# A change to a kernel

A Trainium2 kernel in raw Bass. Each change is traced through the code before it is run; then its result is given, and at the end why.

## The inputs

The reference program's inputs, by name, type and shape:

~~~text
L0_attn_a_x: float32 [16, 512, 128]
L0_attn_a_w_in: float32 [384, 128]
L0_attn_a_b_in: float32 [384]
L0_attn_a_w_out: float32 [128, 128]
L0_attn_a_b_out: float32 [128]
L0_attn_b_Wqkv: float32 [384, 128]
L0_attn_b_Wo: float32 [128, 128]
L0_attn_b_log_xi: float32 [16]
L0_attn_b_pi_gate_logit: float32 [16]
L0_attn_b_e_gate_logit: float32 [16]
L0_ffn_gate_w: float32 [16, 128]
L0_ffn_Wg: float32 [16, 256, 128]
L0_ffn_Wu: float32 [16, 256, 128]
L0_ffn_Wd: float32 [16, 128, 256]
L0_ffn_Ws_g: float32 [256, 128]
L0_ffn_Ws_u: float32 [256, 128]
L0_ffn_Ws_d: float32 [128, 256]
~~~

## The kernel

This version passes the check below. Parts that the changes do not touch are left out, as marked.

~~~python
from contextlib import ExitStack
import math
import numpy as np
import concourse.bass as bass
from concourse import mybir
F32 = mybir.dt.float32
BF16 = mybir.dt.bfloat16
U32 = mybir.dt.uint32
I32 = mybir.dt.int32
ALU = mybir.AluOpType
ACT = mybir.ActivationFunctionType
AX = mybir.AxisListType
P = 128
B, N, D = 16, 512, 128
H, DH = 16, 8
T = N // P
E, FE, CAP = 16, 256, 64
FJ = FE // P
EPS = 1e-5
MASKED = -1.0e30
STRIDE_A, SEG_A = 4, 64
SLOT = 64
DECAY_AT, MAX_AT = 6 * DH, 6 * DH + 3
ROWS1, ROWS2 = MAX_AT, MAX_AT + 3
ANGLE_STEPS = (15, 22)
POSITIONS = 1 + DH // 2
POOL_SETUP = {True: 26, False: 24}
SCALE = 1.0 / math.sqrt(DH)
def need(eng, sem, value):
    if isinstance(value, int) and value <= 0:
        return
    eng.wait_ge(sem, value)
def need_apart(eng, sem, value, least):
    if isinstance(value, int):
        return need(eng, sem, value)
    at = eng.to_reg(value)
    eng.wait_ge(sem, least)
    eng.wait_ge(sem, at)
class Count:
    def __init__(self, sem, per_turn):
        self.sem, self.per_turn = sem, per_turn
    def turn(self, i):
        self.base, self.n = self.per_turn * i, 0
    def add(self, ins):
        ins.then_inc(self.sem, 1)
        self.n += 1
    def wait(self, eng):
        eng.wait_ge(self.sem, self.base + self.n)
    def wait_apart(self, eng):
        need_apart(eng, self.sem, self.base + self.n, self.n)
    def end(self, what):
        assert self.n == self.per_turn, (what, self.n, self.per_turn)
def live(m, count):
    return not isinstance(m, int) or 0 <= m < count
def pipeline(eng, body, count, peel, drain):
    for n in range(peel):
        body(n, n % 2, n // 2)
    with eng.Fori(peel // 2, count // 2) as j:
        body(2 * j, 0, j)
        body(2 * j + 1, 1, j)
    for n in range(count, count + drain):
        body(n, n % 2, n // 2)
def moe_block(nc, tag, src, dst, xn_dram, gate_w, w_exp, w_sh, wd_sh):
    UNITS = 2 * FJ
    ROUNDS = CAP // 8
    EARLY = 2
    AHEAD = 6
    PAIRS = B // 2
    HALF = B // 2
    xn_rows = xn_dram.rearrange("b n d -> (b n) d")
    dst_rows = dst.rearrange("b n d -> (b n) d")
    with ExitStack() as ctx:
        def sb(name, shape, dt=F32):
            return ctx.enter_context(nc.sbuf_tensor(f"{tag}_{name}", shape, dt))
        def sem(name):
            return ctx.enter_context(nc.semaphore(f"{tag}_{name}"))
        ps = ctx.enter_context(nc.psum_tensor(f"{tag}_ps", [P, 8, 512], F32))
# ... lines 78 to 98 left out
        rows = sb("rows", [P, 2, N])
# ... lines 100 to 113 left out
        pool_setup = sem("pool_setup")
# ... lines 115 to 154 left out
        def wait_h(eng, n, j):
            if isinstance(n, int) and n < EARLY:
                need(eng, h_early, FJ * n + j + 1 if n >= 0 else 0)
            else:
                eng.wait_ge(h_ready, FJ * (n - EARLY) + j + 1)
        def wait_y(eng, n):
            if isinstance(n, int) and n < EARLY:
                need(eng, y_early, n + 1)
            else:
                eng.wait_ge(y_ready, n - EARLY + 1)
        def beside(eng, step):
            step(HALF, EARLY, 0)
            step(HALF + 1, EARLY + 1, 1)
            with eng.Fori(1, HALF // 2 - 1) as j:
                step(2 * j + HALF, 2 * j + EARLY, 0)
                step(2 * j + HALF + 1, 2 * j + EARLY + 1, 1)
            step(B - 2, EARLY + HALF - 2, 0)
            step(B - 1, EARLY + HALF - 1, 1)
        @block.sync
        def _(sp):
            def load_x(b, s):
                sp.dma_start(xr[:, bass.ds(b * T, T), :],
                             src[b].rearrange("(t p) d -> p t d", p=P)).then_inc(x_loaded[s], 16)
# ... lines 178 to 182 left out
            def store_xn(n, s):
                sp.wait_ge(xn_ready, n + 1)
                sp.dma_start(xn_dram[n].rearrange("(t p) d -> p t d", p=P), xn[:, s, :, :])\
                    .then_inc(xn_stored[s], 16)
            def norm_step(n, s, half):
                if live(n + 2, B):
                    sp.wait_ge(x_loaded[s], 16 * (half + 1))
                    load_x(n + 2, s)
                store_xn(n, s)
            norm_step(0, 0, 0)
            norm_step(1, 1, 0)
            with sp.Fori(1, HALF // 2) as j:
                norm_step(2 * j, 0, j)
                norm_step(2 * j + 1, 1, j)
            def expert_load(n, s, half):
                need(sp, e_down, n - 1)
                sp.dma_start(wexp[:, s, :], w_exp[n]).then_inc(w_loaded[s], 16)
            def load_again(n, s):
                need(sp, turned_again, n - 1)
                sp.dma_start(xn_again[:, s, :, :], xn_dram[n].rearrange("(t p) d -> p t d", p=P))\
                    .then_inc(xn_back[s], 16)
            def store_y(m, ms):
                wait_y(sp, m)
                sp.dma_start(dst[m].rearrange("(t p) d -> p t d", p=P), y[:, ms, :, :]).then_inc(y_stored[ms], 16)
            def beside_step(n, q, s):
                if not isinstance(n, int) or n + 2 < B:
                    sp.wait_ge(x_loaded[s], 8 * (n - s) + 16)
                    load_x(n + 2, s)
                load_again(q + 2, s)
                if not isinstance(n, int) or n > HALF:
                    store_xn(n - 1, 1 - s)
                if not isinstance(n, int) or q > EARLY:
                    store_y(q - 1, 1 - s)
# ... lines 216 to 234 left out
        @block.gpsimd
        def _(pool):
            nc.gpsimd.memset(ident[:], 0.0).then_inc(pool_setup, 1)
            nc.gpsimd.memset(expo[:], -0.5).then_inc(pool_setup, 1)
            nc.gpsimd.iota(roff_i[:], [[0, 1]], base=0, channel_multiplier=1).then_inc(pool_setup, 1)
            pool.wait_ge(pool_setup, 3)
            nc.gpsimd.affine_select(out=ident[:], in_=ident[:], compare_op=ALU.not_equal, fill=1.0, base=0,
                                    pattern=[[-1, P]], channel_multiplier=1).then_inc(pool_setup, 1)
            def rstd_step(n, s, half):
                if live(n, B):
                    pool.wait_ge(var_ready, n + 1)
                    nc.gpsimd.tensor_tensor(rstd[:, s, :], ve[:, s, :], expo[:], ALU.pow).then_inc(rstd_ready, 1)
            pipeline(pool, rstd_step, HALF, 2, 0)
            for n in range(EARLY + 1):
                for j in range(FJ):
                    if n < EARLY:
                        if j == 0:
                            need(pool, down_done, n - 1)
                        pool.wait_ge(gelu_done, FJ * n + j + 1)
                        nc.gpsimd.tensor_tensor(hT[:, n % 2, j, 0:512], gel[:, j, :], up[:, j, :], ALU.mult)\
                            .then_inc(h_early, 1)
                    if j == 0 and n > 0:
                        pool.wait_ge(y_copied, n)
                        y_m = y[:, (n - 1) % 2, :, :]
                        nc.gpsimd.tensor_tensor(y_m, y_m, xr[:, (n - 1) * T:n * T, :], ALU.add).then_inc(y_early, 1)
            def indices(e, k):
                return bass.IndirectOffsetOnAxis(ap=tokens[:, e * PAIRS + k:e * PAIRS + k + 1], axis=0)
            def gather(e, k):
                g = k // (PAIRS // 2)
                if k % (PAIRS // 2) == 0:
                    need(pool, gathered[g][e % 2], 16 * PAIRS // 2 * (e // 2))
                written = xn_rows[0:(g + 1) * HALF * N, :]
                nc.gpsimd.indirect_dma_start(xg[:, e, k, :], None, written, indices(e, k))\
                    .then_inc(gathered[g][e % 2], 16)
            pool.wait_ge(tokens_ready, 1)
            for s in range(2):
                pool.wait_ge(xn_stored[s], 16 * HALF // 2)
            first_half = [(e, k) for e in range(E) for k in range(PAIRS // 2)]
            for n in range(HALF, B):
# ... lines 274 to 276 left out
            for e, k in first_half[5 * HALF:]:
                gather(e, k)
            pool.wait_ge(tokens_ready, 2)
            for s in range(2):
                pool.wait_ge(xn_stored[s], 16 * B // 2)
            for e in range(AHEAD):
                for k in range(PAIRS // 2, PAIRS):
                    gather(e, k)
            for s in range(2):
                pool.wait_ge(y_stored[s], 16 * B // 2)
            for e in range(E):
                for k in range(PAIRS):
                    g = k // (PAIRS // 2)
                    if k % (PAIRS // 2) == 0:
                        pool.wait_ge(eo_ready, 2 * e + g + 1)
                        need(pool, scattered[g], 16 * PAIRS // 2 * e)
                    nc.gpsimd.indirect_dma_start(dst_rows, indices(e, k), eo[:, e % 2, k, :], None,
# ... lines 294 to 298 left out
        def _(act):
            def copy_xnT(n, s, bank):
                act.wait_ge(turned, n + 1)
                need(act, logits_done, n - 1)
                nc.scalar.activation(xnT[:, s, :], ps[:, bank, :], ACT.Copy).then_inc(xnT_ready, 1)
            def copy_logits(m, bank):
                act.wait_ge(logits_done, m + 1)
                nc.scalar.activation(lg[:, bass.ds(m * T, T), :],
                                     ps[:, bank, 0:T * E].rearrange("p (t e) -> p t e", e=E), ACT.Copy)\
                    .then_inc(logits_read, 1)
            def norm_step(n, s, half):
                if live(n, HALF):
                    copy_xnT(n, s, s)
                if live(n - 1, HALF):
                    copy_logits(n - 1, 3 - s)
            def exp_half(g):
                act.wait_ge(shifted, g + 1)
                part = lg[:, g * HALF * T:(g + 1) * HALF * T, :]
                nc.scalar.activation(part, part, ACT.Exp).then_inc(exped, 1)
            def copy_again(n, s):
                act.wait_ge(turned_again, n + 1)
                need(act, gu_done, FJ * (n - 1))
                nc.scalar.activation(againT[:, s, :], ps[:, 0, :], ACT.Copy).then_inc(again_ready, 1)
            def copy_y(m):
                act.wait_ge(down_done, m + 1)
                need(act, y_stored[m % 2], 16 * (m // 2))
                nc.scalar.activation(y[:, m % 2, :, :], ps[:, 6, :].rearrange("p (t d) -> p t d", d=D), ACT.Copy)\
                    .then_inc(y_copied, 1)
            def shared_step(n, s, early, stop=False):
                for j in range(FJ):
                    act.wait_ge(gu_done, FJ * n + j + 1)
                    wait_h(act, n - 1, j)
                    last = nc.scalar.activation(gel[:, j, :], ps[:, 2 + 2 * j, :], ACT.Gelu)
                    if early:
                        last = nc.scalar.activation(up[:, j, :], ps[:, 3 + 2 * j, :], ACT.Copy)
                    last.then_inc(gelu_done, 1)
                    if j == 0 and not stop:
                        copy_again(n + 1, 1 - s)
                    if j == 0 and early and n > 0:
                        copy_y(n - 1)
            def beside_step(n, q, s):
                shared_step(q, s, False)
                if not isinstance(n, int) or n > HALF:
                    copy_xnT(n - 1, 1 - s, 1)
                if not isinstance(n, int) or n > HALF + 1:
                    copy_logits(n - 2, 7)
# ... lines 345 to 359 left out
            def copy_gathered(n, s):
                act.wait_ge(e_turned, n + 1)
                need(act, e_gu, UNITS * (n - 1))
                nc.scalar.activation(xgT[:, s, :].rearrange("p (a c) -> p a c", a=2), ps[:, 0:2, :], ACT.Copy)\
                    .then_inc(xgT_ready, 1)
            def expert_step(n, s, last_expert=False):
                for u in range(UNITS):
                    act.wait_ge(e_gu, UNITS * n + u + 1)
                    if isinstance(n, int) and n == 0 and u < 2:
                        wait_h(act, B - 1, FJ - 1)
                    else:
                        act.wait_ge(e_h, UNITS * n + u - 1)
                    nc.scalar.activation(gel[:, u % 2, :], ps[:, 2 + 2 * (u % 2), :], ACT.Gelu).then_inc(e_gelu, 1)
                    if u == UNITS - 2 and not last_expert:
                        copy_gathered(n + 1, 1 - s)
# ... lines 375 to 383 left out
        def _(pe):
            pe.wait_ge(pool_setup, 4)
            pe.wait_ge(consts_loaded, 48)
            def turn(n, s, bank):
                pe.wait_ge(xn_ready, n + 1)
                for t in range(T):
                    last = nc.tensor.transpose(ps[:, bank, t * P:(t + 1) * P], xn[:, s, t, :], ident[:])
                last.then_inc(turned, 1)
            def logits(m, ms, bank):
                pe.wait_ge(xnT_ready, m + 1)
                for t in range(T):
                    last = nc.tensor.matmul(ps[:, bank, t * E:(t + 1) * E], xnT[:, ms, t * P:(t + 1) * P],
                                            gw[:], start=True, stop=True)
                last.then_inc(logits_done, 1)
            def norm_step(n, s, half):
                if live(n, HALF):
                    need(pe, xnT_ready, n - 1)
                    turn(n, s, s)
                if live(n - 1, HALF):
                    need(pe, logits_read, n - 2)
                    logits(n - 1, 1 - s, 3 - s)
            def turn_beside(m, ms):
                pe.wait_ge(xnT_ready, m)
                turn(m, ms, 1)
            def logits_beside(m, ms):
                pe.wait_ge(logits_read, m)
                logits(m, ms, 7)
            def turn_rows(g):
                pe.wait_ge(probs_ready, g + 1)
                pe.wait_ge(logits_read, (g + 1) * HALF)
                for t in range(T):
                    last = nc.tensor.transpose(ps[:, 7, t * P:(t + 1) * P], pr[:, g, t, :], ident[:])
                last.then_inc(rows_turned, 1)
            def turn_top(g):
                pe.wait_ge(top_ready, g + 1)
                nc.tensor.transpose(ps[:, 7, 0:P], topd[:, g, :, :].rearrange("p a c -> p (a c)"), ident[:])
                nc.tensor.transpose(ps[:, 7, P:2 * P], posd[:, g, :, :].rearrange("p a c -> p (a c)"), ident[:])\
                    .then_inc(top_turned, 1)
            def turn_again(n, s):
                pe.wait_ge(xn_back[s], 8 * (n - s) + 16)
                need(pe, again_ready, n)
                for t in range(T):
                    last = nc.tensor.transpose(ps[:, 0, t * P:(t + 1) * P], xn_again[:, s, t, :], ident[:])
                last.then_inc(turned_again, 1)
            def down(m, ms):
                wait_h(pe, m, FJ - 1)
                wait_y(pe, m - 1)
                for t in range(T):
                    for j in range(FJ):
                        last = nc.tensor.matmul(ps[:, 6, t * D:(t + 1) * D], hT[:, ms, j, t * P:(t + 1) * P],
                                                wdsh[:, j, :], start=(j == 0), stop=(j == FJ - 1))
                last.then_inc(down_done, 1)
            def shared_step(n, s, start=False, stop=False):
                pe.wait_ge(again_ready, n + 1)
                for j in range(FJ):
# ... lines 439 to 448 left out
            def beside_step(n, q, s):
                shared_step(q, s, isinstance(n, int) and n == HALF)
                if not isinstance(n, int) or n > HALF:
                    turn_beside(n - 1, 1 - s)
                if not isinstance(n, int) or n > HALF + 1:
                    logits_beside(n - 2, s)
# ... lines 455 to 475 left out
            def turn_expert(n):
                for g in range(2):
                    pe.wait_ge(gathered[g][n % 2], 16 * PAIRS // 2 * (n // 2 + 1))
                if n == 0:
                    pe.wait_ge(xnT_ready, B)
                    pe.wait_ge(again_ready, B)
                need(pe, xgT_ready, n)
                for k in range(PAIRS):
                    last = nc.tensor.transpose(ps[:, k // 4, (k % 4) * P:(k % 4 + 1) * P], xg[:, n, k, :], ident[:])
                last.then_inc(e_turned, 1)
# ... lines 486 to 520 left out
        def _(dve):
            chain = Count(vchain, 2 * T)
            def measure(n, s):
                chain.turn(n)
                dve.wait_ge(x_loaded[s], 8 * (n - s) + 16)
                for t in range(T):
                    chain.add(nc.vector.bn_stats(stats[:, s, t, :], xr[:, bass.ds(n * T + t, 1), :]
                                                 .rearrange("p a d -> p (a d)")))
                chain.wait_apart(dve)
                for t in range(T):
                    chain.add(nc.vector.bn_aggr(mv[:, s, t, :], stats[:, s, t, :]))
                chain.wait(dve)
                nc.vector.tensor_scalar(ve[:, s, :], mv[:, s, :, 1], EPS, None, ALU.add).then_inc(var_ready, 1)
                chain.end("normalisation")
            def norm(m, ms):
                dve.wait_ge(rstd_ready, m + 1)
                need(dve, turned, m - 1)
                need(dve, xn_stored[ms], 8 * (m - ms))
                for t in range(T):
                    last = nc.vector.tensor_scalar(xn[:, ms, t, :], xr[:, bass.ds(m * T + t, 1), :]
                                                   .rearrange("p a d -> p (a d)"),
                                                   mv[:, ms, t, 0:1], rstd[:, ms, t:t + 1],
                                                   ALU.subtract, ALU.mult)
                last.then_inc(xn_ready, 1)
            def norm_step(n, s, half):
                if live(n, HALF):
                    measure(n, s)
                if live(n - 1, HALF):
                    norm(n - 1, 1 - s)
            at = [0]
            def link(ins):
                ins.then_inc(router_chain, 1)
                at[0] += 1
                dve.wait_ge(router_chain, at[0])
# ... lines 555 to 569 left out
            def take_rows(g):
                dve.wait_ge(rows_turned, g + 1)
                link(nc.vector.tensor_copy(rows[:, g, :], ps[:, 7, :]))
            def top_round(g, r):
                at8 = slice(8 * r, 8 * r + 8)
                link(nc.vector.max(top[:, g, at8], rows[:, g, :]))
                link(nc.vector.max_index(pos[:, g, at8], top[:, g, at8], rows[:, g, :]))
                if r < ROUNDS - 1:
                    link(nc.vector.match_replace(rows[:, g, :], top[:, g, at8], rows[:, g, :], -1.0))
# ... lines 579 to 593 left out
            def add_x(m, ms):
                dve.wait_ge(down_done, m + 1)
                dve.wait_ge(y_stored[ms], 8 * (m - ms))
                nc.vector.tensor_tensor(y[:, ms, :, :], ps[:, 6, :].rearrange("p (t d) -> p t d", d=D),
                                        xr[:, bass.ds(m * T, T), :], ALU.add).then_inc(y_ready, 1)
            def shared_step(n, s):
                dve.wait_ge(down_done, n - 1)
                for j in range(FJ):
                    dve.wait_ge(gelu_done, FJ * n + j + 1)
                    nc.vector.tensor_tensor(hT[:, s, j, 0:512], gel[:, j, :], ps[:, 3 + 2 * j, :], ALU.mult)\
                        .then_inc(h_ready, 1)
                    if j == 0 and not (isinstance(n, int) and n == EARLY):
                        add_x(n - 1, 1 - s)
# ... lines 607 to 617 left out
            def beside_step(n, q, s):
                measure(n, s)
                if not isinstance(n, int) or n > HALF:
                    norm(n - 1, 1 - s)
                shared_step(q, s)
# ... lines 623 to 635 left out
            def weigh(m, ms):
                dve.wait_ge(e_down, m + 1)
                for c in range(2):
                    if not isinstance(m, int) or m >= 2:
                        dve.wait_ge(scattered[c], 16 * PAIRS // 2 * (m - 1))
                    nc.vector.tensor_tensor(
                        eo[:, ms, 4 * c:4 * c + 4, :], ps[:, 6 + c, :].rearrange("p (k d) -> p k d", d=D),
                        weight[:, bass.ds(m, 1), 4 * c:4 * c + 4].rearrange("p a k -> p (a k)")
                        .unsqueeze(2).to_broadcast([P, 4, D]), ALU.mult).then_inc(eo_ready, 1)
            def expert_step(n, s):
                need(dve, e_down, n - 1)
                for u in range(UNITS):
                    a, j = u // FJ, u % FJ
                    dve.wait_ge(e_gelu, UNITS * n + u + 1)
                    nc.vector.tensor_tensor(hT[:, s, j, a * 512:(a + 1) * 512], gel[:, u % 2, :],
                                            ps[:, 3 + 2 * (u % 2), :], ALU.mult).then_inc(e_h, 1)
                    if u == 0 and not (isinstance(n, int) and n == 0):
                        weigh(n - 1, 1 - s)
# ... lines 654 to 660 left out
    def __init__(self, i, odd, now, before, filled0, read0, first_slot, least=None):
        self.i, self.odd, self.now, self.before = i, odd, now, before
        self.filled0, self.read0, self.first_slot = filled0, read0, first_slot
        self.least = least or self
        self.uses = [u for u in now if u[1]]
        self.uses_before = [u for u in before if u[1]]
        self.at = {label: k for k, (label, _) in enumerate(self.uses)}
    def slot(self, label):
        return (self.first_slot + self.at[label]) % 3
    def filled(self, label):
        return self.filled0 + self.at[label] + 1
    def read(self, label):
        k = self.at[label]
        reader = self.uses[k][1]
        return reader, self.read0[reader] + sum(r == reader for _, r in self.uses[:k + 1])
    def read_before(self, label):
        k = [u[0] for u in self.uses_before].index(label)
        reader = self.uses_before[k][1]
        return reader, self.read0[reader] - sum(r == reader for _, r in self.uses_before[k + 1:])
    def freed(self, label):
        k = self.at[label] - 3
        if k >= 0:
            return self.read(self.uses[k][0])
        if len(self.uses_before) + k >= 0:
            return self.read_before(self.uses_before[k][0])
        return None
def attention_block(nc, tag, src, dst, turns, w_qkv, w_o, causal_tiles, bias=None, gates=None, keep=None):
    whole = causal_tiles
    SETS = H // 4
    WIDE = P // 4
    BANKS = ((0, 1, 2), (3,))
# ... lines 692 to 695 left out
    for half in range(2):
# ... lines 697 to 713 left out
    NG, NM = len(exp_groups), len(max_groups)
    GS = NG // SETS
    RING = 2 * GS
    max_half, exp_half = NM // 2, NG // 2
    split_at, turn_at = (9, 14) if whole else (4, 7)
    LEAD = 3
    def events(i):
        x, m, e, f = (0 <= i + d < turns for d in (2, 1, 0, -1))
        out = []
        def add(stage, *named):
            if stage:
                out.extend(named)
        def max_group(g):
            add(m and g < NM, (f"max{g}", "dve"))
# ... lines 728 to 738 left out
        for g in range(NG):
# ... lines 740 to 751 left out
            for s in range(SETS - 1):
                for k in range(T):
                    add(e and g == GS * (s + 1) + 1 + (k if whole else 0), (f"pv{s}{k}", None))
            for c in range(4):
                add(x and g == min(split_at + c, NG - 1), (f"split{c}", None))
# ... lines 757 to 762 left out
    def counts(i):
        uses = [r for _, r in events(i) if r]
        return {"filled": len(uses), **{r: uses.count(r) for r in ("act", "dve")}}
    def step_of(i):
        before = [counts(j) for j in range(-2, i)]
        total = {key: sum(c[key] for c in before) for key in ("filled", "act", "dve")}
        return Step(i, i % 2, events(i), events(i - 1), total["filled"], total, total["filled"] % 3)
    def step_in_loop(n, odd):
        least, full = step_of(2 + odd), counts(2)
        ahead = {key: least.read0[key] + 2 * full[key] * (n - 1) for key in full}
        assert 2 * full["filled"] % 3 == 0
        return Step(2 * n + odd, odd, least.now, least.before, ahead["filled"], ahead, least.first_slot, least)
    def run(eng, work):
        start = turns if loop_pairs == 0 else 1
        for i in range(-2, start + 1):
            work(step_of(i))
        if loop_pairs:
            with eng.Fori(1, 1 + loop_pairs) as n:
                work(step_in_loop(n, 0))
                work(step_in_loop(n, 1))
            for i in range(2 + 2 * loop_pairs, turns + 1):
                work(step_of(i))
    with ExitStack() as ctx:
        def sb(name, shape, dt=F32):
            return ctx.enter_context(nc.sbuf_tensor(f"{tag}_{name}", shape, dt))
        def sem(name):
            return ctx.enter_context(nc.semaphore(f"{tag}_{name}"))
        ps = ctx.enter_context(nc.psum_tensor(f"{tag}_ps", [P, 8, 512], F32))
        ident = sb("ident", [P, P])
        identb = sb("identb", [P, P], BF16)
        select = sb("select", [P, 3, 4, DH + 1])
        mask_q = sb("mask_q", [P, P], BF16)
        mask_k = sb("mask_k", [P, P], BF16)
        wqkv = sb("wqkv", [P, 3 * D])
        wo = sb("wo", [P, D])
        xr = sb("xr", [P, turns * T, D])
        stats = sb("stats", [P, T, 6])
        mv = sb("mv", [P, T, 2])
        ve = sb("ve", [P, T])
        expo = sb("expo", [P, T])
        rstd = sb("rstd", [P, T])
        xn = sb("xn", [P, T, D])
        xnT = sb("xnT", [P, T * P])
        qkv = sb("qkv", [P, 2, T, 3 * D])
        rest = sb("rest", [P, 2, T, D])
        stk = sb("stk", [P, 2, 2, T * H, SLOT], BF16)
        qT = sb("qT", [P, 2, H // 2, T * P], BF16)
        kT = sb("kT", [P, 2, H // 2, T * P], BF16)
        v1 = sb("v1", [P, T, H, WIDE])
        v1_sets = [(4 * s, (DH + 1) * (s % 3)) for s in range(SETS)]
        mx = sb("mx", [P, T * H])
        mrest = sb("mrest", [P, 2, T * H])
        pT = sb("pT", [P, RING, 1024])
        ot = sb("ot", [P, 2, T * P])
        osum = sb("osum", [P, 2, T * H // 2])
        on = sb("on", [P, T, D])
# ... lines 819 to 821 left out
        pool_setup = sem("pool_setup")
# ... lines 823 to 861 left out
        def slot(k):
            return ps[:, 2 * k:2 * k + 2, :].rearrange("p a c -> p (a c)")
        def wait_read(eng, step, label):
            reader, count = step.read(label)
            eng.wait_ge(psum_read[reader], count)
        @block.sync
        def _(sp):
            def load(j):
                sp.dma_start(xr[:, bass.ds(j * T, T), :], src(j)).then_inc(x_loaded, 16)
# ... lines 871 to 873 left out
            if whole:
                for c in range(3):
                    sp.dma_start(lin[:, c, :], gates[c].unsqueeze(0).to_broadcast([P, H]))\
                        .then_inc(consts_loaded, 16)
            else:
                sp.dma_start(brow[:], bias).then_inc(consts_loaded, 16)
            if keep:
                sp.dma_start(*keep).then_inc(kept, 16)
            sp.sem_inc(y_free, 1)
            def work(step):
                i = step.i
                for label, _ in step.now:
                    if label == "stats":
                        if not isinstance(i, int) or i > -2:
                            sp.wait_ge(x_loaded, 16 * (i + 2))
                            load(i + 2)
                    elif label == "proj":
                        wait_read(sp, step, "proj")
                        sp.dma_start(dst(i - 1), y[:, :, :]).then_inc(y_stored, 16)
                        sp.wait_ge(y_stored, 16 * i)
                        sp.sem_inc(y_free, 1)
            run(sp, work)
            if keep:
                sp.wait_ge(kept, 16)
        @block.gpsimd
        def _(pool):
            if whole:
                nc.gpsimd.iota(pos_i[:], [[P, T]], base=0, channel_multiplier=1).then_inc(pool_setup, 1)
                for f in range(DH // 2):
                    value = float(np.float32(math.pi) ** np.float32(1.0 - 2 * f / DH))
                    nc.gpsimd.memset(freq[:, f:f + 1], value).then_inc(pool_setup, 1)
            first = POSITIONS if whole else 0
            nc.gpsimd.memset(expo[:], -0.5).then_inc(pool_setup, 1)
            nc.gpsimd.memset(ident[:], 0.0).then_inc(pool_setup, 1)
            nc.gpsimd.memset(mask_q[:], 0.0).then_inc(pool_setup, 1)
            nc.gpsimd.memset(mask_k[:], 0.0).then_inc(pool_setup, 1)
            nc.gpsimd.memset(stk[:, :, :, :, DECAY_AT:SLOT].rearrange("p a b n s -> p (a b n) s"), 0.0)\
                .then_inc(pool_setup, 1)
            nc.gpsimd.memset(v1[:], 0.0).then_inc(pool_setup, 1)
            pool.wait_ge(pool_setup, first + 6)
            nc.gpsimd.affine_select(out=ident[:], in_=ident[:], compare_op=ALU.not_equal, fill=1.0, base=0,
                                    pattern=[[-1, P]], channel_multiplier=1).then_inc(pool_setup, 1)
            nc.gpsimd.affine_select(out=mask_q[:], in_=mask_q[:], compare_op=ALU.is_ge, fill=MASKED, base=0,
                                    pattern=[[-1, P]], channel_multiplier=1).then_inc(pool_setup, 1)
            nc.gpsimd.affine_select(out=mask_k[:], in_=mask_k[:], compare_op=ALU.is_ge, fill=MASKED, base=0,
                                    pattern=[[1, P]], channel_multiplier=-1).then_inc(pool_setup, 1)
            for h, c in v1_sets:
                nc.gpsimd.memset(v1[:, :, h:h + 4, c + DH:c + DH + 1], 1.0).then_inc(pool_setup, 1)
            for turn in range(2):
                nc.gpsimd.memset(stk[:, turn, 0, :, DECAY_AT:DECAY_AT + 3], 1.0).then_inc(pool_setup, 1)
                nc.gpsimd.memset(stk[:, turn, 1, :, MAX_AT:MAX_AT + 3], 1.0).then_inc(pool_setup, 1)
            pool.wait_ge(pool_setup, first + 17)
            nc.gpsimd.tensor_copy(identb[:], ident[:]).then_inc(pool_setup, 1)
            for n in range(3):
                c = (DH + 1) * n
                nc.gpsimd.tensor_copy(select[:, n, :, :],
                                      ident[:].rearrange("p (j c) -> p j c", c=WIDE)[:, :, c:c + DH + 1])\
                    .then_inc(pool_setup, 1)
            if not whole:
                nc.gpsimd.memset(ones1[:], 1.0).then_inc(pool_setup, 1)
                pool.wait_ge(pool_setup, 22)
                nc.gpsimd.memset(mask_q[SEG_A:P, 0:SEG_A], MASKED).then_inc(pool_setup, 1)
                pool.wait_ge(pool_setup, 23)
                nc.gpsimd.memset(mask_k[0:SEG_A, SEG_A:P], MASKED).then_inc(pool_setup, 1)
            chain = Count(pool_chain, 4)
            def work(step):
                i, j, odd = step.i, step.i + 2, step.odd
                labels = [label for label, _ in step.now]
                if "aggregate" in labels:
                    pool.wait_ge(var_ready, j + 1)
                    nc.gpsimd.tensor_tensor(rstd[:], ve[:], expo[:], ALU.pow).then_inc(rstd_ready, 1)
                if "exp0" in labels:
                    if "pv33" in labels:
                        need_apart(pool, pv_done, SETS * i, SETS * step.least.i)
                    for h, c in v1_sets:
                        last = nc.gpsimd.tensor_copy(v1[:, :, h:h + 4, c:c + DH],
                                                     qkv[:, odd, :, 2 * D + h * DH:2 * D + (h + 4) * DH]
                                                     .rearrange("p t (h e) -> p t h e", e=DH))
                    last.then_inc(v_copied, 1)
                if "qkv1" in labels and whole:
                    if isinstance(i, int) and i == -2:
                        pool.wait_ge(setup_act, 3)
                    chain.turn(j)
                    wait_read(pool, step, "qkv1")
                    even, one = (qkv[:, odd, :, bass.ds(o, D, step=2)] for o in range(2))
                    cos, sin = (cs[:, c, :, :, :].rearrange("p t a x -> p t (a x)") for c in range(2))
                    for c, (a, b) in enumerate(((even, cos), (one, sin), (even, sin), (one, cos))):
                        chain.add(nc.gpsimd.tensor_tensor(tmp[:, c, :, :], a, b, ALU.mult))
                    chain.wait(pool)
                    need(pool, split_done, j)
                    nc.gpsimd.tensor_tensor(rot[:, :, bass.ds(0, D, step=2)], tmp[:, 0, :, :], tmp[:, 1, :, :],
                                            ALU.subtract)
                    nc.gpsimd.tensor_tensor(rot[:, :, bass.ds(1, D, step=2)], tmp[:, 2, :, :], tmp[:, 3, :, :],
                                            ALU.add).then_inc(rotated, 1)
                    chain.end("rotation")
            run(pool, work)
        @block.scalar
        def _(act):
# ... lines 972 to 979 left out
            def work(step):
                i, odd = step.i, step.odd
                for label, reader in step.now:
                    if label == "stack":
                        act.wait_ge(split_done, i + 3)
                        for a, b in ((0, 1), (0, 2), (4, 3)):
                            last = nc.scalar.activation(stk[:, odd, 0, :, b * DH:(b + 1) * DH],
                                                        stk[:, odd, 0, :, a * DH:(a + 1) * DH], ACT.Copy)
                        last.then_inc(stack_ready["act"], 1)
                    if label[:2] == "ot":
                        b = int(label[2:])
                        act.wait_ge(pv_done, SETS * (i - 1) + BANKS[b][-1] + 1)
                        nc.scalar.activation(ot[:, b, :], ps[:, 6 + b, :], ACT.Copy).then_inc(ot_copied, 1)
                    if reader != "act":
                        continue
                    here = slot(step.slot(label))
                    act.wait_ge(psum_filled, step.filled(label))
                    if label[:3] == "exp":
                        g = int(label[3:])
                        if g % GS == 0:
                            need(act, pv_done, SETS * i + g // GS - 1)
                        nc.scalar.activation(pT[:, g % RING, :], here, ACT.Exp, scale=SCALE)\
                            .then_inc(psum_read["act"], 1)
                    elif label[:3] == "qkv":
                        c = int(label[3:])
                        if c == 0:
                            need(act, v_copied, i + 1)
                            need(act, split_done, i + 1)
                        nc.scalar.activation(qkv[:, odd, 2 * c:2 * c + 2, :],
                                             here.rearrange("p (a x) -> p a x", a=2)[:, :, 0:3 * D],
                                             ACT.Copy).then_inc(psum_read["act"], 1)
                    elif label == "oT":
                        nc.scalar.activation(oT[:], here[:, 0:T * P], ACT.Copy).then_inc(psum_read["act"], 1)
                    else:
                        out, turn = {"k0": (kT, odd), "k1": (kT, 1 - odd), "r0": (qT, odd), "r1": (qT, odd)}[label]
                        c = int(label[1])
                        nc.scalar.activation(out[:, turn, 4 * c:4 * c + 4, :],
                                             here.bitcast(BF16).rearrange("p (a x) -> p a x", a=4),
                                             ACT.Copy).then_inc(psum_read["act"], 1)
            run(act, work)
        @block.tensor
        def _(pe):
            pe.wait_ge(pool_setup, POOL_SETUP[whole])
            pe.wait_ge(consts_loaded, 80 if whole else 48)
            def side(x, turn, h, rows, c0, n):
                r0 = SLOT * (h % 2)
                return x[r0:r0 + rows, turn, h // 2, c0:c0 + n]
            def ps_strided(out, first, count, gap):
                if gap == P:
                    return out[:, first:first + count * P].rearrange("p (x k) -> p x k", k=P)
                whole_bank = out[:, first // 512 * 512:first // 512 * 512 + 512]
                at = first % 512
                if 512 % gap == 0:
                    return whole_bank.rearrange("p (x k) -> p x k", k=gap)[:, at // gap:at // gap + count, at % gap:at % gap + P]
                assert at == 0 and gap == 384 and count == 2
                return whole_bank.rearrange("p (x k) -> p x k", k=P)[:, bass.ds(0, 2, step=3), :]
            def wait_reads(step, *uses):
                for reader in psum_read:
                    found = [(use(step.least)[1], use) for use in uses
                             if use(step.least) is not None and use(step.least)[0] == reader]
                    if found:
                        count, use = max(found, key=lambda x: x[0])
                        need_apart(pe, psum_read[reader], use(step)[1], count)
            def work(step):
                i, odd, least = step.i, step.odd, step.least.i
                for label, reader in step.now:
                    if label[:2] == "pv":
# ... lines 1047 to 1055 left out
                        for h in range(4 * s, 4 * s + 4):
                            g, col = where[h, k]
                            n_q, row = len(askers(k)) * P, WIDE * (h % 4)
                            last = nc.tensor.matmul(ps[row:row + WIDE, 6 + b, k * P:k * P + n_q],
                                                    v1[:, k, h, :], pT[:, g % RING, col:col + n_q],
                                                    start=(s == BANKS[b][0] and k == 0),
# ... lines 1062 to 1075 left out
                    if kind in ("k", "q", "r"):
                        turn = 1 - odd if label in ("k1", "q1") else odd
                        if label == "k0":
                            need_apart(pe, stack_ready["dve"], i + 3, least + 3)
                        if label == "q0":
                            need_apart(pe, stack_ready["act"], i + 3, least + 3)
                        if label == "r0":
                            need_apart(pe, neg_max_ready, i + 1, least + 1)
                        for pair in range(4 * number, 4 * number + 4):
                            for t in range(T):
                                at = ((pair % 4) * T + t) * P
                                last = nc.tensor.transpose(
                                    out.bitcast(BF16)[:, at:at + P],
                                    stk[:, turn, int(kind == "k"), t * H + 2 * pair:t * H + 2 * pair + 2, :]
                                    .rearrange("p a s -> p (a s)"), identb[:])
                    elif kind == "max":
                        t, h0, heads, n_keys, pitch = max_groups[number]
                        for h in range(h0, h0 + heads):
                            col = 512 * (h % 2) + pitch * ((h - h0) // 2)
                            nc.tensor.matmul(out[:, col:col + n_keys], side(qT, 1 - odd, h, ROWS1, t * P, P),
                                             side(kT, 1 - odd, h, ROWS1, seen(t)[0] * P, n_keys),
                                             start=h < h0 + 2, stop=False, skip_group_check=True)
                        each = heads // 2
                        for bank in range(2):
                            diag = out[:, 512 * bank:512 * bank + each * pitch].rearrange("p (x k) -> p x k", k=pitch)
                            last = nc.tensor.matmul(diag[:, :, n_keys - P:n_keys], identb[:],
                                                    mask_q[:].unsqueeze(1).to_broadcast([P, each, P]),
                                                    start=False, stop=True, skip_group_check=True)
                    elif kind == "exp":
                        begun = set()
                        for h, k, col in exp_groups[number]:
                            n_q = len(askers(k)) * P
                            nc.tensor.matmul(out[:, col:col + n_q], side(kT, odd, h, ROWS2, k * P, P),
                                             side(qT, odd, h, ROWS2, k * P, n_q),
                                             start=h % 2 not in begun, stop=False, skip_group_check=True)
                            begun.add(h % 2)
                        for bank in range(2):
                            at = sorted(col - 512 * bank for h, _, col in exp_groups[number] if h % 2 == bank)
                            gap = at[1] - at[0] if len(at) > 1 else P
                            assert at == [at[0] + gap * x for x in range(len(at))], at
                            first = 512 * bank + at[0]
                            diag = out[:, first:first + gap * (len(at) - 1) + P]
                            if len(at) > 1:
                                diag = ps_strided(out, first, len(at), gap)
                            last = nc.tensor.matmul(diag, identb[:],
                                                    mask_k[:].unsqueeze(1).to_broadcast([P, len(at), P])
                                                    if len(at) > 1 else mask_k[:],
                                                    start=False, stop=True, skip_group_check=True)
                    elif kind == "xnT":
                        need_apart(pe, xn_ready, i + 3, least + 3)
                        for t in range(T):
                            last = nc.tensor.transpose(out[:, t * P:(t + 1) * P], xn[:, t, :], ident[:])
                    elif kind == "qkv":
                        for a in range(2):
                            t = 2 * number + a
                            part = out[:, 512 * a:512 * a + 3 * D]
                            last = nc.tensor.matmul(part, xnT[:, t * P:(t + 1) * P], wqkv[:], start=True, stop=whole)
                            if not whole:
                                last = nc.tensor.matmul(part, ones1[:], brow[0:1, 0:3 * D], start=False, stop=True)
                    elif kind == "sums":
                        need_apart(pe, ot_copied, 2 * i, 2 * least)
                        for b, sets in enumerate(BANKS):
                            for t in range(T):
                                at = 512 * (t // 2) + ((t % 2) * H + 4 * sets[0]) * (DH + 1)
                                last = nc.tensor.matmul(out[:, at:at + 4 * len(sets) * (DH + 1)],
                                                        ot[:, b, t * P:(t + 1) * P],
                                                        select[:, 0:len(sets), :, :]
                                                        .rearrange("p s j e -> p (s j e)"), start=True, stop=True)
                    elif kind == "oT":
                        for t in range(T):
                            last = nc.tensor.transpose(out[:, t * P:(t + 1) * P], on[:, t, :], ident[:])
                    elif kind == "proj":
                        for t in range(T):
                            part = out[:, t * D:(t + 1) * D]
                            last = nc.tensor.matmul(part, oT[:, t * P:(t + 1) * P], wo[:], start=True, stop=whole)
                            if not whole:
                                last = nc.tensor.matmul(part, ones1[:], brow[0:1, 3 * D:4 * D],
                                                        start=False, stop=True)
                    last.then_inc(psum_filled, 1)
            run(pe, work)
        @block.vector
        def _(dve):
            if not whole:
                dve.wait_ge(pool_setup, POOL_SETUP[whole])
            at = [0]
            def link(ins):
                ins.then_inc(setup_chain, 1)
                at[0] += 1
                dve.wait_ge(setup_chain, at[0])
# ... lines 1165 to 1191 left out
            def setup_decay():
# ... lines 1193 to 1196 left out
                link(nc.vector.tensor_scalar(dec[:], dec[:], 1.0 / SCALE, None, ALU.mult))
                dve.wait_ge(pool_setup, POOL_SETUP[whole])
                k_dec = [[stk[:, turn, 1, :, DECAY_AT + c] for c in range(3)] for turn in range(2)]
                link(nc.vector.tensor_copy(k_dec[0][0], dec[:]))
# ... lines 1201 to 1205 left out
            PARTS_CHAIN = 2 * T + 6
# ... lines 1207 to 1211 left out
                def part(c, n):
                    return stk[:, step.odd, c, :, n * DH:(n + 1) * DH].rearrange("p (t h) e -> p t h e", h=H)
                def whole_value(c):
                    return source[:, :, c * D:(c + 1) * D].rearrange("p t (h e) -> p t h e", e=DH)
                def left(c):
                    return rest[:, c, :, :].rearrange("p t (h e) -> p t h e", e=DH)
# ... lines 1218 to 1239 left out
            def work(step):
                i, j, odd = step.i, step.i + 2, step.odd
                setup_now = whole and isinstance(i, int) and i == -2
                def tile(t):
                    return xr[:, bass.ds(j * T + t, 1), :].rearrange("p a d -> p (a d)")
                for label, reader in step.now:
# ... lines 1246 to 1298 left out
                    elif label == "xnT":
                        nc.vector.tensor_copy(xnT[:], here[:, 0:T * P]).then_inc(psum_read["dve"], 1)
                        if setup_now:
                            angles(1)
# ... lines 1303 to 1324 left out
def kernel(**inputs):
# ... lines 1326 to 1329 left out
    def put(name, a):
        a = np.ascontiguousarray(a)
        arrays[name] = a
        return nc.dram_tensor(name, a.shape, mybir.dt.from_np(a.dtype), kind="ExternalInput").ap()
# ... lines 1334 to 1349 left out
    out = nc.dram_tensor("out", (B, N, D), F32, kind="ExternalOutput").ap()
    xn = nc.dram_tensor("xn", (B, N, D), F32, kind="Internal").ap()
    x1, x2, x3 = (nc.dram_tensor(f"x{n}", (B, N, D), F32, kind="Internal").ap() for n in (1, 2, 3))
# ... lines 1353 to 1364 left out
~~~

## The check

Each version is built for the chip and then run in the instruction-level simulator with its race detector on. The run must end, and the outputs must be finite and agree with the reference within bounds. A version can fail by a data race, a semaphore race, a deadlock, NaN or inf, wrong values, a read of memory that it has not written, or a refusal by the build. The simulator fills memory that was never written with NaN and refuses most reads of bytes that still belong to an earlier tile.

## Change 1, to the kernel above

~~~diff
--- before.py
+++ after.py
@@ -1096,10 +1096,11 @@
                                              side(kT, 1 - odd, h, ROWS1, seen(t)[0] * P, n_keys),
                                              start=h < h0 + 2, stop=False, skip_group_check=True)
                         each = heads // 2
-                        for bank in range(2):
+                        for rows, bank in ((0, 0), (1, 1), (1, 0), (0, 1)):
+                            half = slice(SLOT * rows, SLOT * rows + SLOT)
                             diag = out[:, 512 * bank:512 * bank + each * pitch].rearrange("p (x k) -> p x k", k=pitch)
-                            last = nc.tensor.matmul(diag[:, :, n_keys - P:n_keys], identb[:],
-                                                    mask_q[:].unsqueeze(1).to_broadcast([P, each, P]),
+                            last = nc.tensor.matmul(diag[:, :, n_keys - P:n_keys], identb[half, :],
+                                                    mask_q[half, :].unsqueeze(1).to_broadcast([SLOT, each, P]),
                                                     start=False, stop=True, skip_group_check=True)
                     elif kind == "exp":
                         begun = set()
@@ -1109,17 +1110,13 @@
                                              side(qT, odd, h, ROWS2, k * P, n_q),
                                              start=h % 2 not in begun, stop=False, skip_group_check=True)
                             begun.add(h % 2)
-                        for bank in range(2):
+                        for rows, bank in ((0, 0), (1, 1), (1, 0), (0, 1)):
+                            half = slice(SLOT * rows, SLOT * rows + SLOT)
                             at = sorted(col - 512 * bank for h, _, col in exp_groups[number] if h % 2 == bank)
                             gap = at[1] - at[0] if len(at) > 1 else P
                             assert at == [at[0] + gap * x for x in range(len(at))], at
-                            first = 512 * bank + at[0]
-                            diag = out[:, first:first + gap * (len(at) - 1) + P]
-                            if len(at) > 1:
-                                diag = ps_strided(out, first, len(at), gap)
-                            last = nc.tensor.matmul(diag, identb[:],
-                                                    mask_k[:].unsqueeze(1).to_broadcast([P, len(at), P])
-                                                    if len(at) > 1 else mask_k[:],
+                            last = nc.tensor.matmul(ps_strided(out, 512 * bank + at[0], len(at), gap), identb[half, :],
+                                                    mask_k[half, :].unsqueeze(1).to_broadcast([SLOT, len(at), P]),
                                                     start=False, stop=True, skip_group_check=True)
                     elif kind == "xnT":
                         need_apart(pe, xn_ready, i + 3, least + 3)
~~~

### Trace

1. The diff, hunk by hunk.
- Hunk 1 (`kind == "max"`): the two mask matmuls become four, in the order (rows, bank) = (0,0), (1,1), (1,0), (0,1). The operands become `identb[half, :]` and `mask_q[half, :]` broadcast to `[SLOT, each, P]`. The output `diag` is unchanged: banks 2k and 2k+1 of the slot. `last` increments `psum_filled`.
- Hunk 2 (`kind == "exp"`): the same split with `mask_k`. The output is now always `ps_strided(out, 512 * bank + at[0], len(at), gap)`, also for `len(at) == 1`, and the mask is always broadcast to `[SLOT, len(at), P]`.

2. Does the split give the same sum? A matmul computes `lhsT.T @ rhs`. With `half` = 0:64, `identb[0:64, :]` is [64, 128], and its transpose times `mask_q[0:64]` puts mask rows 0 to 63 on output partitions 0 to 63 and zeros on partitions 64 to 127. With `half` = 64:128, `identb[64:128, :]` holds its ones in columns 64 to 127, so mask rows 64 to 127 land on partitions 64 to 127 and zeros elsewhere. Each bank appears once with rows 0 and once with rows 1. The total per bank equals the old single product, exactly, since only zeros are added besides.

3. Do all four accumulate? All carry `start=False`. The score matmuls before them write the same columns on all 128 partitions, with `start=h < h0 + 2` or `start=h % 2 not in begun` only on the first matmul into each bank. The Trainium skill, PSUM — Partial Sum Buffer, states that a matmul without the first flag adds where the written bit is set, and that the last flag has no observable effect on hardware. So the second mask matmul into a bank, issued after one with `stop=True`, still adds on the chip's rules. Both matmuls per bank carry `skip_group_check=True`, which is the switch that covers a matmul outside an open group. The values hold.

4. Are the new operands legal? `identb` and `mask_q`/`mask_k` are BF16 in SBUF. Both operands of each matmul use the same `half`, so they start on the same partition, 0 or 64, with K = 64. The output starts on partition 0 with 128 partitions. Partitions come from dim 0 only, and the broadcast is a step-0 free dimension, as before. The moving size `each * P` or `len(at) * P` is unchanged. All 128 rows of these tiles are written by the pool memsets and `affine_select` or `tensor_copy(identb[:], ident[:])`, behind `pe.wait_ge(pool_setup, POOL_SETUP[whole])`. No unwritten byte is read.

5. The `len(at) == 1` path. Here `gap = P`, so `ps_strided` returns `out[:, first:first + P].rearrange("p (x k) -> p x k", k=P)`, shape [128, 1, 128], the same columns as the old `out[:, first:first + P]`. The mask becomes [64, 1, 128]. The shapes agree. For `len(at) > 1` the call is the old one.

6. Semaphores. `last.then_inc(psum_filled, 1)` still fires once per label, now on the (0,1) matmul. The Trainium skill, TensorE: Matmul & The Clock Gate, states that matmuls start and end in program order, so the increment on the last one covers the other three. Counts in `Step.filled` do not change, and no wait was removed. There is no new path to a deadlock or a semaphore race.

7. Neighbours on TensorE: which row tile writes which bank? The score matmuls use `side`, with `r0 = SLOT * (h % 2)`, and write `col = 512 * (h % 2) + ...`. Even heads read partitions 0 to 47 (ROWS1 = MAX_AT = 51, so 0 to 50; ROWS2 = 54, so 0 to 53) and write bank 0 of the slot. Odd heads read from partition 64 and write bank 1. The figure 47 just given is wrong; the ranges are 0 to 50 and 0 to 53. In the old code each bank thus had one partial row tile, followed by a full 128-row matmul that occupies every row group.

8. The new sequence for a max group, for example `h0 = 0`, `heads = 4`, slot 0:
- h0: rows 0, bank 0. h1: rows 64, bank 1. h2: rows 0, bank 0. h3: rows 64, bank 1.
- mask (0,0): rows 0 to 63, bank 0.
- mask (1,1): rows 64 to 127, bank 1.
- mask (1,0): rows 64 to 127, bank 0.
- mask (0,1): rows 0 to 63, bank 1.
The group tables are left out, but every group with this loop emits these four.

9. Is bank 0 now written from two row tiles with nothing between them? Mask (0,0) writes `diag[:, :, n_keys - P:n_keys]` of bank 0 on all four quadrants from row tile 0. Mask (1,0) writes the same columns from row tile 64, two instructions later. No `wait_ge` and no `then_inc` stands inside the loop. The PSUM page cited in step 3 states that different row tiles may not access one bank at the same time, that software must synchronise them, and that such a pair raised a collision when measured. The TensorE page shows matmuls on different row groups running concurrently, starts a few nanoseconds apart.

10. Does the chosen order close it? Mask (1,0) shares its rows with mask (1,1), so it follows that one through the tile. Nothing links it to the end of mask (0,0) except an argument by timing: (0,0) and (1,1) have equal length and (0,0) starts first. In-order completion says that (0,0) ends before (1,0) ends, not before it starts writing. For bank 1 the case is tighter. Mask (1,1) writes it from rows 64, and mask (0,1) writes it from rows 0. Mask (0,1) shares rows only with (0,0), and needs nothing from (1,1) beyond start order, so it can begin while (1,1) still drains into bank 1. The order is a timing hope, not a synchronisation, and the suspicion stays open.

11. The exp hunk repeats the pattern with `mask_k` in slot banks 0/1, 2/3 or 4/5, on every exp group. It comes later: `max_group` is added under `m`, one step ahead of `e`, so the first max group at step i = -1 meets the conflict first.

12. Weighing. Values, shapes, initialised memory and semaphore counts all close (steps 2 to 6). The one open finding is two TensorE writes from different row tiles into the same bank and columns without a semaphore or a full-array matmul between them, present in the instruction stream on every schedule. It should be reported as a PSUM bank conflict at the third mask matmul of the first max group. The remaining doubt is whether the simulator treats queue order on TensorE as sufficient here, in which case the arithmetic would pass, or whether the build rejects the pair first. The forecast is a data race on PSUM.

Verdict before the run: it fails with a data race (chance of passing: 35 in 100).

### Result

The version failed with a data race.

~~~text
PsumBankConflict: PSUM bank conflict (core 0): PE WRITE(a_ps) and the earlier PE WRITE(a_ps) both use PSUM bank 4, partitions 0-31, and nothing orders them: the earlier instruction is PE instruction #53 and engine PE is only synchronized with PE instructions through #44. PSUM collision: two Tensor Engine matmuls from different row tiles (stationary operands at SBUF partitions 0 and 64, tiling mode 64x128) write the same PSUM bank quadrant (partitions 0-127 and 0-127) without ordering. The PE array runs different row tiles of one tiling mode concurrently; on trn2 this is NRT error 1004 (PSUM_COLLISION) at 4 or more fp32 columns per matmul and silently wrong sums at 1-2 columns.
Prior Instruction I-380 :  PE Matmult out=[dt.float32@a_ps_set+2048:[[4096, 128], [1, 512]]] in=[dt.bfloat16@a_mask_q_set:[[128, 64], [0, 4], [1, 128]], dt.bfloat16@a_identb_set:[[128, 64], [1, 128]]] start_tensor_calc=False stop_tensor_calc=True tile_size=(64, 128) tile_position=(0, 0) 
Current Instruction I-382 :  PE Matmult out=[dt.float32@a_ps_set+2048:[[4096, 128], [1, 512]]] in=[dt.bfloat16@a_mask_q_set+8192:[[128, 64], [0, 4], [1, 128]], dt.bfloat16@a_identb_set+8192:[[128, 64], [1, 128]]] start_tensor_calc=False stop_tensor_calc=True tile_size=(64, 128) tile_position=(64, 0) 
~~~

## Trying a fix

Steps 9 and 10 found this fault. PE #53, I-380, is mask (0,0) from partition 0; I-382 is mask (1,0) from partition 64, into the same columns of bank 4, with PE synchronized only through #44. A repair must wait for mask (1,1) before either crossed half, in both hunks.

~~~diff
--- before.py
+++ after.py
@@ -763,8 +763,9 @@
     def counts(i):
         uses = [r for _, r in events(i) if r]
-        return {"filled": len(uses), **{r: uses.count(r) for r in ("act", "dve")}}
+        masked = sum(1 for label, r in events(i) if r and label[:3] in ("max", "exp"))
+        return {"filled": len(uses), "masked": masked, **{r: uses.count(r) for r in ("act", "dve")}}
     def step_of(i):
         before = [counts(j) for j in range(-2, i)]
-        total = {key: sum(c[key] for c in before) for key in ("filled", "act", "dve")}
+        total = {key: sum(c[key] for c in before) for key in ("filled", "masked", "act", "dve")}
         return Step(i, i % 2, events(i), events(i - 1), total["filled"], total, total["filled"] % 3)
     def step_in_loop(n, odd):
@@ -817,4 +818,5 @@
         osum = sb("osum", [P, 2, T * H // 2])
         on = sb("on", [P, T, D])
+        halves_done = sem("halves_done")
         oT = sb("oT", [P, T * P])
         y = sb("y", [P, T, D])
@@ -1034,4 +1036,8 @@
                 assert at == 0 and gap == 384 and count == 2
                 return whole_bank.rearrange("p (x k) -> p x k", k=P)[:, bass.ds(0, 2, step=3), :]
+            def part_halves(step, label, done):
+                k = 1 + [u[0] for u in step.uses if u[0][:3] in ("max", "exp")].index(label)
+                done.then_inc(halves_done, 1)
+                need_apart(pe, halves_done, step.read0["masked"] + k, step.least.read0["masked"] + k)
             def wait_reads(step, *uses):
                 for reader in psum_read:
@@ -1099,4 +1105,6 @@
                         for rows, bank in ((0, 0), (1, 1), (1, 0), (0, 1)):
                             half = slice(SLOT * rows, SLOT * rows + SLOT)
+                            if (rows, bank) == (1, 0):
+                                part_halves(step, label, last)
                             diag = out[:, 512 * bank:512 * bank + each * pitch].rearrange("p (x k) -> p x k", k=pitch)
                             last = nc.tensor.matmul(diag[:, :, n_keys - P:n_keys], identb[half, :],
@@ -1113,4 +1121,6 @@
                         for rows, bank in ((0, 0), (1, 1), (1, 0), (0, 1)):
                             half = slice(SLOT * rows, SLOT * rows + SLOT)
+                            if (rows, bank) == (1, 0):
+                                part_halves(step, label, last)
                             at = sorted(col - 512 * bank for h, _, col in exp_groups[number] if h % 2 == bank)
                             gap = at[1] - at[0] if len(at) > 1 else P
~~~

Matmuls complete in order, so the wait on mask (1,1) also covers mask (0,0) and the scores; both crossed halves then start with their banks idle. The new risk is the count: one increment per max or exp group, carried through the loop as `masked`. A wrong total would deadlock or race, and the added semaphore and register-held waits could meet a build limit. The totals follow the scheme that `psum_filled` already uses, so a pass is likely. Chance of passing: 82 in 100.

The patched version passed the check.

The run confirms that one wait on PE's own completion, with the `masked` totals, satisfies the race detector; the patched version was not run on a chip. It cures the fault and keeps the split. The cause's "must wait for mask (1,1)" is too strong: mask (1,0) needs only (0,0) complete. Overlap between the two pairs is given up. `masked` rests partly on left-out `events`; the `exp` hunk was not tested alone.

## Why change 1 failed

The deciding rule comes from the message and from the Trainium skill, PSUM — Partial Sum Buffer: different row tiles of one tiling mode may not write one bank quadrant at once, and software must order them. In the kernel before the change, `h % 2` fixed both the rows in `side` and the bank, and each mask matmul used all 128 rows. The fault is real on a chip: that page reports error 1004 for such pairs at 4 or more fp32 columns.

The trace in hindsight. Step 9 decided it.

Step 7 has "partitions 0 to 47"; the ranges are 0 to 50 and 0 to 53, as that step then states.

The result settles both doubts of step 12: the build accepts the pair, and TensorE queue order does not satisfy the checker across row tiles.

Step 8 took slot 0 and 4 heads as an example; the reported group is in slot 2 with `each` = 4, so 8 heads. Step 3 guessed what `skip_group_check` does. Step 10 calls bank 1 "tighter" without support: mask (0,1) starts in program order behind (1,0), which shares its rows with (1,1). Steps 11 and 12 took the "first max group" from partly left-out `events`; the message confirms `mask_q`, and "first" is only likely.

To carry over. When a 128-row matmul is split into 64-row pieces, list for each PSUM bank the start partition and row count of every matmul that writes it. Two different row tiles of one tiling mode on one bank and quadrant need a semaphore wait or an explicit drain between them, or a layout that keeps the bank on one tile; issue order does not do it.
